# A change to a kernel

A Trainium2 kernel in raw Bass. Each change is traced through the code before it is run; then its result is given, and at the end why.

## The inputs

From the reference program:

~~~python
kernel_name = 'mk_decoder_preln_d1_seqx_r4_fce3a7'
~~~

The reference program's inputs, by name, type and shape:

~~~text
x: float32 [4, 512, 512]
ctx_1024: float32 [4, 512, 256]
L0_attn_g_norm: float32 [512]
L0_attn_Wq: float32 [512, 2048]
L0_attn_Wkv: float32 [512, 256]
L0_attn_Wout: float32 [2048, 512]
L0_attn_g_out: float32 [512]
L0_xattn_in_proj_w: float32 [512, 256]
L0_xattn_conv_w: float32 [512, 4]
L0_xattn_conv_b: float32 [512]
L0_xattn_x_proj_w: float32 [48, 512]
L0_xattn_dt_proj_w: float32 [512, 16]
L0_xattn_dt_proj_b: float32 [512]
L0_xattn_A_log: float32 [512, 16]
L0_xattn_D: float32 [512]
L0_ffn_gate_weight: float32 [32, 512]
L0_ffn_gate_up_proj: float32 [32, 384, 512]
L0_ffn_down_proj: float32 [32, 512, 192]
L0_ffn_layer_alpha: float32 []
~~~

## The kernel

This version passes the check below. Parts that the changes do not touch are left out, as marked.

~~~python
from contextlib import ExitStack
import numpy as np
import concourse.bass as bass
from concourse import mybir
F32 = mybir.dt.float32
F32R = mybir.dt.float32r
I32 = mybir.dt.int32
U32 = mybir.dt.uint32
ALU = mybir.AluOpType
ACT = mybir.ActivationFunctionType
AX = mybir.AxisListType.X
P = 128
NB, T, D = 4, 512, 512
TT, KT = T // P, D // P
H, DH = 16, 128
G = H // 4
GROUP = 4 * DH
DM, DI, DS, DC, DR = 256, 512, 16, 4, 16
ET, MT = DI // P, DM // P
XD = DR + 2 * DS
NE, INTER, TOPK, TAU = 32, 192, 8, 0.05
NTOK = NB * T
CAP = NTOK
MIN_BLK = 2
QUAD = 4
LIST_COLS = NE + 1
# ... lines 27 to 33 stand in the diff
N_RAW, N_SPLIT = 4, 4
W_PARTS = ((0, W_EXP * 3 // 10), (W_EXP * 3 // 10, W_EXP))
# ... lines 36 to 45 left out
C_ID, C_TRI, C_ONE = 0, P, 2 * P
C_BASE, C_REV, C_TOK = 3 * P, 3 * P + NE, 3 * P + 2 * NE
C_BLK = C_TOK + NB * TT
C_ROW, C_ADD = C_BLK + 2, C_BLK + 4
# ... lines 50 to 55 stand in the diff
    def __init__(self, jobs, norms, job0, norm0, step0):
        self.jobs, self.norms, self.job0, self.norm0, self.step0, self.steps = jobs, norms, job0, norm0, step0, 0
# ... lines 58 to 66 left out
def constants():
# ... lines 68 to 73 left out
    c[:, C_REV:C_REV + NE] = NE - np.arange(NE)[None, :]
    c[:, C_TOK:C_BLK] = p[:, None] + P * np.arange(NB * TT)[None, :]
    blk = p[:, None] + P * np.arange(2)[None, :]
# ... lines 77 to 83 stand in the diff
    with ctx:
        def sb(name, shape, dt=F32):
            return ctx.enter_context(nc.sbuf_tensor(name, shape, dt))
        def sem(name):
# ... lines 88 to 94 stand in the diff
        wq_dram = dram("wq_dram", [G, P, 2, KT, GROUP])
        lists = dram("lists", [LIST_ROWS, LIST_COLS])
        xf_dram = dram("xf_dram", [NTOK, D])
# ... lines 98 to 100 left out
        entry = sb("entry", [P, TT, LIST_COLS])
        slot = sb("slot", [P, TT, 8], I32)
        carry = sb("carry", [P, NE])
        row_n = sb("row_n", [P, NE])
        const = sb("const", [P, C_ALL])
        ident, tri, ones = const[:, C_ID:C_ID + P], const[:, C_TRI:C_TRI + P], const[:, C_ONE:C_ONE + P]
        stage_a = ExitStack()
        def sb(name, shape, dt=F32):
            return stage_a.enter_context(nc.sbuf_tensor(name, shape, dt))
# ... lines 110 to 115 stand in the diff
        g_norm = sb("g_norm", [P, KT])
        g_out = sb("g_out", [P, D])
        conv_w = sb("conv_w", [P, ET, DC])
        conv_b = sb("conv_b", [P, ET])
        dt_b = sb("dt_b", [P, ET])
# ... lines 121 to 150 stand in the diff
        wq_raw = o_t[:].rearrange("p h t -> p (h t)").rearrange("p (k n) -> p k n", k=KT)
        wkv_raw = b_bc[:].rearrange("p i t -> p (i t)").rearrange("p (k n) -> p k n", k=KT)
# ... lines 153 to 173 left out
        def sb(name, shape, dt=F32):
            return ctx.enter_context(nc.sbuf_tensor(name, shape, dt))
        w_raw = sb("w_raw", [P, N_RAW, W_EXP])
# ... lines 177 to 185 stand in the diff
        ht_lo = sb("ht_lo", [P, P], F32R)
        y_ring = sb("y_ring", [P, QUAD, D])
        nb_i, nb_f, cum_f, before_f = sb("nb_i", [P, NE], I32), sb("nb_f", [P, NE]), sb("cum_f", [P, NE]), sb("before_f", [P, NE])
# ... lines 189 to 191 left out
        tab = sb("tab", [P, T_LAST + 1], I32)
        blocks = sb("blocks", [1, 6 * P], I32)
        S = {n: sem(n) for n in """
            w_in_sb x_in xfirst_in ctx_in bc_written bc_in0 bc_in1 wkv_in wq_in wq_out0 wq_out1 wq_out2 wq_out3 wq_in0 wq_in1 wout_in0 wout_in1 wout_in2 wout_in3 x2_out
            inp_ps xT_ps kv_ps kT_ps qp_ps qT_ps s_ps pv_ps oT_ps xd_ps dt_ps wout_used op_ps yT_ps fT_ps lg_ps rank_ps
            neg_a_ok act_step rs_ln rs_seed xpad_ok xnT_ok ksq_ok v_ok kT_ok wqhi_ok wkvhi_ok u_ok xd_ok dt_ev sp_e sp_ln qss_ok qT_ok
            exp_ok dA_ok oT_ok sz_ok fT_ok rexp_ok
# ... lines 199 to 209 stand in the diff
        INPUTS_IN_LAST_GROUP = {1: DS - 3}
        block = ctx.enter_context(nc.Block())
        def wait_apart(eng, semaphore, value):
            if isinstance(value, int):
                eng.wait_ge(semaphore, value)
                return
            count = eng.to_reg(value)
            eng.wait_ge(S["w_in_sb"], 16 * N_W)
            eng.wait_ge(semaphore, count)
# ... lines 219 to 227 stand in the diff
            row(NB - 1, row_places(NB - 1, True), True)
        def gate_up_w(w, e):
            return w[:, bass.ds(e % N_SPLIT, 1), 0:GU_COLS].rearrange("p o (k n) -> p (o k) n", k=KT)
        def down_w(w, e):
            return w[:, bass.ds(e % N_SPLIT, 1), GU_COLS:].rearrange("p o (r d) -> p (o r) d", r=2)
        def part_w(w, e, part, ring):
            return w[:, bass.ds(e % ring, 1), W_PARTS[part][0]:W_PARTS[part][1]].rearrange("p o n -> p (o n)")
        @block.sync
        def _(sp):
            def load_ctx(r):
                sp.dma_start(ctx_t[:], a["ctx_t"][bass.ds(r * DM, DM), :].rearrange("(m p) l -> p m l", p=P)).then_inc(S["ctx_in"], 16)
                sp.dma_start(w_in, a["w_in_t"].rearrange("(m p) e -> p m e", p=P)).then_inc(S["ctx_in"], 16)
# ... lines 240 to 290 left out
            def row(b, at, last):
# ... lines 292 to 312 left out
                sp.dma_start(out[bass.ds(b * T, T), :].rearrange("(t p) d -> p t d", p=P), x_sb[:]).then_inc(S["x2_out"], 16)
                wait_apart(sp, S["xf_ok"], b * TT + TT)
                sp.dma_start(xf_dram[bass.ds(b * T, T), :].rearrange("(t p) d -> p t d", p=P), xf[:]).then_inc(S["xf_out"], 16)
                if not last:
# ... lines 317 to 340 stand in the diff
        def _(pe):
            def transpose(out, src):
                return pe.transpose(out, src, ident)
            pe.wait_ge(S["w_in_sb"], 16 * N_W)
            def norm_transposes(r, first, ks):
# ... lines 346 to 351 left out
                for k in ks:
                    if k >= 2:
                        pe.wait_ge(S["xlo_ok"], r * KT + k - 1)
                    for t in range(TT):
                        mm = transpose(bank_q[k % 2][:, t * P:(t + 1) * P], norm[:, t, k * P:(k + 1) * P])
                    mm.then_inc(S["xT_ps"], 1)
            def scan_input(r, first, e):
# ... lines 359 to 363 left out
                for m in range(MT):
                    mm = pe.matmul(bank_q[e % 2][:], w_in[:, m, e * P:(e + 1) * P], ctx_t[:, m, :], start=(m == 0), stop=(m == MT - 1))
                mm.then_inc(S["inp_ps"], 1)
            def keys_values(r, first):
# ... lines 368 to 373 left out
                for t in range(TT):
                    tile = slice(t * P, (t + 1) * P)
                    dst = bank_t[t // 2][:, (t % 2) * 2 * DH:(t % 2 + 1) * 2 * DH]
                    for k in range(KT):
                        pe.matmul(dst, xn_hi[:, k, tile], wkv_hi[:, k, :], start=(k == 0), stop=False)
                        pe.matmul(dst, xn_hi[:, k, tile], wkv_lo[:, k, :], start=False, stop=False)
                        mm = pe.matmul(dst, xn_lo[:, k, tile], wkv_hi[:, k, :], start=False, stop=(k == KT - 1))
                    mm.then_inc(S["kv_ps"], 1)
            def scan_params(r, first):
# ... lines 383 to 386 left out
                for e in range(ET):
                    mm = pe.matmul(bank_t[1][0:XD, :], w_x[:, e, :], state[:, e, :], start=(e == 0), stop=(e == ET - 1))
# ... lines 389 to 509 left out
            def logits(b):
# ... lines 511 to 518 left out
                for t in range(TT):
                    for k in range(KT):
                        mm = pe.matmul(bank_o[0][:, t * NE:(t + 1) * NE], end_s[:, k, t * P:(t + 1) * P], w_gate[:, k, :], start=(k == 0), stop=(k == KT - 1))
                mm.then_inc(S["lg_ps"], 1)
            def ranks(b, last):
# ... lines 524 to 528 left out
                for t in range(TT - 1):
                    mm = pe.matmul(bank_t[0][:, (t + 1) * NE:TT * NE], ones, r["act"][:, t:t + 1, :].to_broadcast([P, TT - 1 - t, NE]),
# ... lines 531 to 545 left out
            def row(b, at, last):
# ... lines 547 to 580 left out
                if not last:
# ... lines 582 to 585 left out
                    pe.wait_ge(S["lgs_ok"], b + 1)
# ... lines 587 to 595 stand in the diff
                mm = pe.matmul(row, cols_f[:, i:i + 1], ident, start=True, stop=True)
            mm.then_inc(S["rows_ps"], 1)
# ... lines 598 to 613 stand in the diff
                for k in range(2):
                    mm = transpose(ht_bank[:, k * P:(k + 1) * P], h_sb[:, k * P:(k + 1) * P])
                mm.then_inc(S["ht_ps"], 1)
            def down(blk, e):
                hi, lo = down_w(w_hi, e), down_w(w_lo, e)
                pe.wait_ge(S["htlo_ok"], blk * 2 + 2)
                pe.wait_ge(S["yb_ok"], blk)
                pe.matmul(y_bank[:], ht_hi[:, 0:P], hi[:, 0, :], start=True, stop=False)
                pe.matmul(y_bank[:], ht_hi[:, 0:P], lo[:, 0, :], start=False, stop=False)
                pe.matmul(y_bank[:], ht_lo[:], hi[:, 0, :], start=False, stop=False)
# ... lines 624 to 646 stand in the diff
            quad(last_quad, True)
        @block.scalar
        def _(act):
            def rs_seed(job, src, scale, eps, w=4):
                act.activation(rs_l[:, 0:w], src, ACT.Ln, scale=scale, bias=eps).then_inc(S["rs_ln"], 1)
                act.wait_ge(S["rs_ln"], job + 1)
                act.activation(rs_y[:, 0:w], rs_l[:, 0:w], ACT.Exp, scale=-0.5).then_inc(S["rs_seed"], 1)
# ... lines 654 to 725 left out
            def decays(r, n):
                act.wait_ge(S["scan_ok"], r * DS + n)
                for e in range(ET):
                    act.activation(dA3[:, e, 1:], delta[:, e, 1:], ACT.Exp,
                                   scale=neg_a[:, bass.ds(n, 1), e:e + 1].rearrange("p a c -> p (a c)")).then_inc(S["dA_ok"], 1)
# ... lines 731 to 733 left out
            def head(r, h, group, j, last_group, at):
# ... lines 735 to 738 left out
                def divide():
                    act.wait_ge(S["oT_ps"], r * H + h)
                    for t in range(TT):
                        act.wait_ge(S["den_ok"], r * H * 2 + h * 2 + (t // 2 + 1))
                        act.activation(o_s[:, t, :], bank_o[t // 2][:, (t % 2) * (DH + 1):(t % 2) * (DH + 1) + DH], ACT.Copy,
                                       scale=den[:, t:t + 1]).then_inc(S["o_ok"], 1)
# ... lines 745 to 765 left out
                if j == 0:
                    act.wait_ge(S["slot_ok"], r)
                act.wait_ge(S["oT_ps"], r * H + h + 1)
                act.activation(o_t[:, bass.ds(h, 1), :].rearrange("p a t -> p (a t)"), bank_t[1][:], ACT.Copy).then_inc(S["oT_ok"], 1)
# ... lines 770 to 773 left out
                elif j in INPUTS_IN_LAST_GROUP:
                    decays(r, INPUTS_IN_LAST_GROUP[j])
# ... lines 776 to 785 stand in the diff
            act.wait_ge(S["w_in_sb"], 16 * N_W)
            act.activation(neg_a[:], neg_a[:], ACT.Exp).then_inc(S["act_step"], 1)
            act.wait_ge(S["act_step"], 1)
            act.activation(neg_a[:], neg_a[:], ACT.Identity, scale=-1.0).then_inc(S["neg_a_ok"], 1)
# ... lines 790 to 794 left out
            act.activation(wkv_hi[:], wkv_raw, ACT.Copy).then_inc(S["wkvhi_ok"], 1)
# ... lines 796 to 815 left out
            def row(b, at, last):
# ... lines 817 to 827 left out
                if last:
# ... lines 829 to 835 stand in the diff
                    scan_u(b + 1)
# ... lines 837 to 846 left out
                for t in range(TT):
                    act.activation(end_s[:, t, :], x_sb[:, t, :], ACT.Silu, scale=rs_r[:, t:t + 1], bias=z_bias[:, t:t + 1]).then_inc(S["sz_ok"], 1)
# ... lines 849 to 854 left out
                for k in range(KT):
                    act.wait_ge(S["fT_ps"], b * KT + k + 1)
                    act.activation(end_s[:, k, :], bank_o[k % 2][:], ACT.Copy).then_inc(S["fT_ok"], 1)
# ... lines 858 to 863 left out
                if not last:
                    q_transposed(b + 1, 0, 0)
# ... lines 866 to 878 stand in the diff
            def ht(blk):
# ... lines 880 to 901 stand in the diff
                if loads:
                    act.wait_ge(S["wlo_ok"], e * 2 + 2)
                    load_part(e + 4, 0)
# ... lines 905 to 911 stand in the diff
                    split(e + 3, 1)
                if loads:
# ... lines 914 to 920 stand in the diff
            expert(NE - 4, True, False)
# ... lines 922 to 925 left out
        def _(dve):
            chain = S["chain"]
            def newton(job, src, scale, eps, w=4):
                n = job * 4
                dve.wait_ge(S["rs_seed"], job + 1)
                dve.tensor_scalar(rs_x[:, 0:w], src, scale, eps, ALU.mult, ALU.add).then_inc(S["nw"], 1)
# ... lines 932 to 954 left out
                def link(ins, apart=False, wait=True):
                    at.steps += 1
                    ins.then_inc(chain, 1)
                    if not wait:
                        return
                    if apart:
                        wait_apart(dve, chain, at.step0 + at.steps)
                    else:
                        dve.wait_ge(chain, at.step0 + at.steps)
# ... lines 964 to 1038 left out
            def head(r, h, group, j, last_group, at):
# ... lines 1040 to 1067 left out
                if not last_group:
                    state_input(r, h + 1, ((j + 1) % 2, group * 2 + (j + 1) // 2))
# ... lines 1070 to 1075 stand in the diff
            dve.wait_ge(S["w_in_sb"], 16 * N_W)
            convolution(0, link)
            norm_lo(0, range(2))
            dve.wait_ge(S["wkvhi_ok"], 1)
            dve.tensor_tensor(wkv_lo[:], wkv_raw, wkv_hi[:].bitcast(F32), ALU.subtract).then_inc(S["wkvlo_ok"], 1)
# ... lines 1081 to 1096 left out
            def row(b, at, last):
# ... lines 1098 to 1106 left out
                for n in range(DS - 2, DS):
                    state_input(b, n, (n % 2, n // 2))
# ... lines 1109 to 1114 stand in the diff
                    for t in range(2):
                        q_norm(b + 1, 0, t, at.job(f"q{t}"))
                    deltas(b + 1, link)
                    k_rest(b + 1)
                norm_stats(at, "o", lambda t: (bank_o + bank_s)[t][:], ready=lambda t: dve.wait_ge(S["op_ps"], b * TT + t + 1))
                for t in range(TT):
                    dve.scalar_tensor_tensor(out=end_s[:, t, :], in0=(bank_o + bank_s)[t][:], scalar=mv[:, t, 0:1], in1=g_out[:],
                                             op0=ALU.subtract, op1=ALU.mult).then_inc(S["on_ok"], 1)
                dve.wait_ge(S["x_in"], b * 16 + 16)
                for t in range(TT):
                    dve.wait_ge(S["on_ok"], b * TT + t + 1)
                    dve.scalar_tensor_tensor(out=x_sb[:, t, :], in0=end_s[:, t, :], scalar=rs_r[:, t:t + 1], in1=x_sb[:, t, :],
                                             op0=ALU.mult, op1=ALU.add).then_inc(S["x1_ok"], 1)
# ... lines 1128 to 1134 left out
                for t in range(TT):
                    dve.wait_ge(S["yT_ps"], b * TT + t + 1)
                    dve.tensor_tensor(x_sb[:, t, :], x_sb[:, t, :], bank_s[t % 2][:], ALU.add).then_inc(S["x2_ok"], 1)
                norm_stats(at, "f", lambda t: x_sb[:, t, :], ready=lambda t: dve.wait_ge(S["x2_ok"], b * TT + t + 1))
# ... lines 1139 to 1145 stand in the diff
                    q_norm(b + 1, 0, 3, at.job("q3"))
                wide = lambda t: t[:].unsqueeze(2).to_broadcast([P, TT, NE])
                exp_row = lambda c: const[:, c:c + NE].unsqueeze(1).to_broadcast([P, TT, NE])
                tt, ts = dve.tensor_tensor, dve.tensor_scalar
                red = lambda dst, src, op, wait=True: link(dve.tensor_reduce(r1[dst][:].unsqueeze(2), src, AX, op), wait=wait)
# ... lines 1151 to 1153 left out
                tt(r["lg"][:], logits, wide(r1["mx"]), ALU.subtract).then_inc(S["lgs_ok"], 1)
# ... lines 1155 to 1198 left out
                ts(slot[:], s8[:], -1.0, float(BIG), ALU.mult, ALU.add).then_inc(S["slot_ok"], 1)
                dve.wait_ge(S["slot_ok"], b + 1)
                link(dve.tensor_reduce(row_n[:].unsqueeze(2), r["act"][:].rearrange("p t e -> p e t"), AX, ALU.add))
                tt(carry[:], carry[:], row_n[:], ALU.add).then_inc(S["carry_ok"], 1)
# ... lines 1203 to 1216 stand in the diff
            dve.wait_ge(S["cnt_ps"], 1)
            step(dve.tensor_scalar(nb_i[:], counts, float((MIN_BLK - 1) * P + 1), float(P - 1), ALU.max, ALU.add))
# ... lines 1219 to 1233 left out
            step(dve.tensor_tensor(cols_f[:, 0:2], at_f[:], const[:, C_ROW:C_ADD], ALU.add))
            step(dve.tensor_tensor(past_f[:], each_blk(before_f), blk_no, ALU.is_equal))
# ... lines 1236 to 1254 stand in the diff
                dve.tensor_tensor(h_sb[:, 0:P], silu_g[:, 0:P], gu_bank[:, INTER:INTER + P], ALU.mult).then_inc(S["h_ok"], 1)
                twice = lambda t: t.unsqueeze(1).to_broadcast([P, 2, half])
                dve.tensor_tensor(h_sb[:, P:].rearrange("p (o c) -> p o c", o=2), twice(silu_g[:, P:]), twice(gu_bank[:, INTER + P:2 * INTER]),
                                  ALU.mult).then_inc(S["h_ok"], 1)
            def ht(blk):
                half = P // 2
# ... lines 1261 to 1293 stand in the diff
            expert(NE - 1, False, True)
        @block.gpsimd
        def _(pool):
# ... lines 1297 to 1301 left out
            def send(t, k, sent):
                pool.indirect_dma_start(out=lists, out_offset=bass.IndirectOffsetOnAxis(ap=slot[:, t, k:k + 1].bitcast(U32), axis=0),
                                        in_=entry[:, t, :], in_offset=None, bounds_check=LIST_ROWS - 1, oob_is_err=False).then_inc(sent, 16)
# ... lines 1305 to 1324 left out
            def send_last(ks):
                for k in ks:
                    for t in range(TT):
                        send(t, k, S[f"sent{k}"])
            def get(r):
                pool.indirect_dma_start(out=x_blk[:, r, :], out_offset=None, in_=xf_dram,
                                        in_offset=bass.IndirectOffsetOnAxis(ap=get_ids[:, r:r + 1].bitcast(U32), axis=0),
                                        bounds_check=NTOK - 1, oob_is_err=False).then_inc(S[f"blk_in{r}"], 16)
# ... lines 1333 to 1362 stand in the diff
    gu = gate_up.transpose(0, 2, 1).reshape(NE, KT, P, 2 * INTER).transpose(0, 2, 1, 3).reshape(NE, P, GU_COLS)
# ... lines 1364 to 1391 left out
~~~

## The check

Each version is built for the chip and then run in the instruction-level simulator with its race detector on. The run must end, and the outputs must be finite and agree with the reference within bounds. A version can fail by a data race, a semaphore race, a deadlock, NaN or inf, wrong values, a read of memory that it has not written, or a refusal by the build. The simulator fills memory that was never written with NaN and refuses most reads of bytes that still belong to an earlier tile.

## Change 1, to the kernel above

~~~diff
--- before.py
+++ after.py
@@ -27,7 +27,7 @@
 LIST_ROWS = (NE + 1) * CAP
 BIG = 1 << 17
 SENT = TT * TOPK * 16
-T_MORE, T_BEFORE, T_LAST = 0, NE, 2 * NE
+T_MORE, T_LAST = 0, NE
 B_ROW, B_LANDED, B_EXPERT = 0, 2 * P, 4 * P
 GU_COLS = KT * 2 * INTER
 W_EXP = GU_COLS + 2 * D
@@ -50,6 +50,7 @@
 C_ALL = C_ADD + 2
 PADS = CAP // P
 EXP_BLK = NTOK // P + QUAD - 1
+N_META = 2 * QUAD
 MAX_BLK = (NTOK * TOPK // P + MIN_BLK * NE + QUAD - 1) // QUAD * QUAD
 ADDED0 = 3 * 16
 class Places:
@@ -77,7 +78,8 @@
     c[:, C_BLK:C_ROW] = blk
     c[:, C_ROW:C_ADD] = blk * P
     c[:, C_ADD:C_ALL] = ADDED0 + 16 * ((blk + 1) // 2 - 1)
-    c[:, C_ALL + NE::LIST_COLS] = NTOK + (p[:, None] * PADS + np.arange(PADS)[None, :]) % P
+    tokens = NTOK + (p[:, None] * PADS + np.arange(PADS)[None, :]) % P
+    c[:, C_ALL + NE::LIST_COLS] = tokens.astype(np.int32).view(np.float32)
     return c
 def decoder_layer(nc, a):
     ctx = ExitStack()
@@ -88,7 +90,8 @@
             return ctx.enter_context(nc.semaphore(name))
         def dram(name, shape):
             return nc.dram_tensor(name, shape, F32, kind="Internal").ap()
-        bank = [ctx.enter_context(nc.psum_tensor(f"bank{i}", [P, 512], F32)) for i in range(8)]
+        pair = ctx.enter_context(nc.psum_tensor("pair", [P, 2, 512], F32))
+        bank = [pair[:, i, :] for i in range(2)] + [ctx.enter_context(nc.psum_tensor(f"bank{i}", [P, 512], F32)) for i in range(2, 8)]
         bank_q, bank_s, bank_o, bank_t = bank[0:2], bank[2:4], bank[4:6], bank[6:8]
         bank_qT = [bank_t[0], bank_q[0], bank_t[0], bank_q[1]]
         bc_dram = dram("bc_dram", [NB, 2 * DS, T])
@@ -110,6 +113,30 @@
         wq = sb("wq", [P, 2, KT, GROUP], F32R)
         wkv_hi, wkv_lo = sb("wkv_hi", [P, KT, 2 * DH], F32R), sb("wkv_lo", [P, KT, 2 * DH], F32R)
         xn_hi, xn_lo = sb("xn_hi", [P, KT, T], F32R), sb("xn_lo", [P, KT, T], F32R)
+        k_t = sb("k_t", [P, T])
+        k_hi, k_lo = sb("k_hi", [P, T], F32R), sb("k_lo", [P, T], F32R)
+        q_s = sb("q_s", [P, TT, 4, DH])
+        q_t = sb("q_t", [P, 2, T])
+        q_hi, q_lo = sb("q_hi", [P, 2, T], F32R), sb("q_lo", [P, 2, T], F32R)
+        probs = sb("probs", [P, KT, T])
+        delta = sb("delta", [P, ET, T])
+        du = sb("du", [P, ET, T])
+        decay = sb("decay", [P, ET * (T + DC - 1)])
+        x_pad = decay[:, :].rearrange("p (e t) -> p e t", e=ET)
+        dA = decay[:, 0:ET * T]
+        dA3 = dA.rearrange("p (e t) -> p e t", e=ET)
+        dbu = sb("dbu", [P, ET, T])
+        b_bc = sb("b_bc", [P, 2, T])
+        c_bc = sb("c_bc", [P, 2, T])
+        v_aug = sb("v_aug", [P, TT, DH + 1])
+        o_s = sb("o_s", [P, TT, DH])
+        k_n = o_s
+        x_dbl = sb("x_dbl", [XD, T])
+        junk = sb("junk", [P, 4, DH], mybir.dt.bfloat16)
+        wout = sb("wout", [P, 4, D])
+        o_t = sb("o_t", [P, H, T])
+        y = sb("y", [P, ET, T])
+        state = sb("state", [P, ET, T])
         w_x = sb("w_x", [P, ET, XD])
         w_dt = sb("w_dt", [DR, DI])
         w_gate = sb("w_gate", [P, KT, NE])
@@ -121,30 +148,6 @@
         d_skip = sb("d_skip", [P, ET])
         neg_a = sb("neg_a", [P, DS, ET])
         alpha = sb("alpha", [P, 1])
-        k_t = sb("k_t", [P, T])
-        k_hi, k_lo = sb("k_hi", [P, T], F32R), sb("k_lo", [P, T], F32R)
-        v_aug = sb("v_aug", [P, TT, DH + 1])
-        q_s = sb("q_s", [P, TT, 4, DH])
-        q_t = sb("q_t", [P, 2, T])
-        q_hi, q_lo = sb("q_hi", [P, 2, T], F32R), sb("q_lo", [P, 2, T], F32R)
-        probs = sb("probs", [P, KT, T])
-        o_s = sb("o_s", [P, TT, DH])
-        k_n = o_s
-        o_t = sb("o_t", [P, H, T])
-        wout = sb("wout", [P, 4, D])
-        delta = sb("delta", [P, ET, T])
-        du = sb("du", [P, ET, T])
-        y = sb("y", [P, ET, T])
-        decay = sb("decay", [P, ET * (T + DC - 1)])
-        x_pad = decay[:, :].rearrange("p (e t) -> p e t", e=ET)
-        dA = decay[:, 0:ET * T]
-        dA3 = dA.rearrange("p (e t) -> p e t", e=ET)
-        dbu = sb("dbu", [P, ET, T])
-        state = sb("state", [P, ET, T])
-        b_bc = sb("b_bc", [P, 2, T])
-        c_bc = sb("c_bc", [P, 2, T])
-        x_dbl = sb("x_dbl", [XD, T])
-        junk = sb("junk", [P, 4, DH], mybir.dt.bfloat16)
         norm = probs
         x_first = q_s[:].rearrange("p t j d -> p t (j d)")
         ctx_t, w_in = q_t, xf[:, 0:MT, :]
@@ -177,9 +180,9 @@
         w_hi = sb("w_hi", [P, N_SPLIT, W_EXP], F32R)
         w_lo = sb("w_lo", [P, N_SPLIT, W_EXP], F32R)
         x_blk = sb("x_blk", [P, QUAD, D])
-        meta = sb("meta", [P, MAX_BLK + EXP_BLK + QUAD + 1, LIST_COLS])
+        meta = sb("meta", [P, N_META, NE])
         get_ids, add_ids = sb("get_ids", [P, QUAD], I32), sb("add_ids", [P, QUAD], I32)
-        xt_hi, xt_lo = sb("xt_hi", [P, KT, P], F32R), sb("xt_lo", [P, KT, P], F32R)
+        xt_hi, xt_lo = sb("xt_hi", [P, 2, KT, P], F32R), sb("xt_lo", [P, 2, KT, P], F32R)
         silu_g = sb("silu_g", [P, INTER])
         h_sb = sb("h_sb", [P, 2 * P])
         ht_hi = sb("ht_hi", [P, 2 * P], F32R)
@@ -199,11 +202,11 @@
             dve_step bn_ok ag_ok nw ln_a ln_x wqlo_ok wkvlo_ok xlo_ok klo_ok qlo_ok conv_ok kn_ok q_ok scan_ok bc_free o_ok on_ok x1_ok zr_ok ys_ok x2_ok xf_ok dbu_ok den_ok y_ok chain
             lgs_ok act_ok slot_ok
             lists_in xf_out sent sent0 sent1 sent2 sent3 sent4 sent5 sent6 sent7
-            w_in meta_in blk_in0 blk_in1 blk_in2 blk_in3
+            w_in0 w_in1 get_in0 get_in1 get_in2 get_in3 add_in0 add_in1 add_in2 add_in3 blk_in0 blk_in1 blk_in2 blk_in3
             cnt_ps xt_ps gu_ps ht_ps y_ps
             whi_ok xthi_ok silu_ok hthi_ok yb_ok
             cnt_step blank_ok tab_ok cols_ok rows_ps rows_ok wlo_ok xtlo_ok h_ok htlo_ok
-            carry_ok ids_ok added0 added1
+            carry_ok added0 added1
             """.split()}
         N_W = 12
         STATES_IN_LAST_GROUP = {0: DS - 4, 2: DS - 3}
@@ -219,9 +222,8 @@
         def wq_stored(eng):
             for g in range(G):
                 eng.wait_ge(S[f"wq_out{g}"], 2 * 16)
-        def span(eng, e):
-            return (eng.value_load(tab[0:1, bass.ds(e, 1)], min_val=MIN_BLK - 1, max_val=EXP_BLK - 1),
-                    eng.value_load(tab[0:1, bass.ds(e + T_BEFORE, 1)], min_val=0, max_val=MAX_BLK))
+        def more_blocks(eng, e):
+            return eng.value_load(tab[0:1, bass.ds(e + T_MORE, 1)], min_val=MIN_BLK - 1, max_val=EXP_BLK - 1)
         def each_row(eng, row):
             with eng.Fori(0, NB - 1) as b:
                 row(b, row_places(b, False), False)
@@ -317,24 +319,39 @@
                     wait_apart(sp, S["x2_out"], b * 16 + 16)
                     load_x(b + 1)
             each_row(sp, row)
-            def load_quad(q):
-                rows = [sp.value_load(blocks[0:1, bass.ds(q * QUAD + (B_ROW + i), 1)], min_val=0, max_val=LIST_ROWS - P) for i in range(QUAD)]
-                if not (isinstance(q, int) and q == 0):
-                    wait_apart(sp, S["meta_in"], q * (QUAD * 16))
-                for i in range(QUAD):
-                    sp.dma_start(meta[:, bass.ds(q * QUAD + i, 1), :].rearrange("p o c -> p (o c)"), lists[bass.ds(rows[i], P), :]).then_inc(S["meta_in"], 16)
+            def list_row(q, r):
+                return sp.value_load(blocks[0:1, bass.ds(q * QUAD + (B_ROW + r), 1)], min_val=0, max_val=LIST_ROWS - P)
+            def load_get(q, r, row):
+                sp.dma_start(meta[:, bass.ds((q * QUAD + r) % N_META, 1), :].rearrange("p o c -> p (o c)"), lists[bass.ds(row, P), 0:NE]).then_inc(S[f"get_in{r}"], 16)
+                sp.dma_start(get_ids[:, r:r + 1], lists[bass.ds(row, P), NE:].bitcast(I32)).then_inc(S[f"get_in{r}"], 16)
+            def load_add(r, row):
+                sp.dma_start(add_ids[:, r:r + 1], lists[bass.ds(row, P), NE:].bitcast(I32)).then_inc(S[f"add_in{r}"], 16)
             sp.wait_ge(S["rows_ok"], 2)
             last_quad = sp.value_load(tab[0:1, T_LAST:T_LAST + 1], min_val=NE * MIN_BLK // QUAD - 1, max_val=MAX_BLK // QUAD - 1)
             sp.wait_ge(S["sent"], (NB - 1) * SENT)
-            early = TOPK * MIN_BLK // QUAD
-            for q in range(early):
-                for k in range(QUAD // MIN_BLK * q, QUAD // MIN_BLK * (q + 1)):
-                    sp.wait_ge(S[f"sent{k}"], TT * 16)
+            def load_quad(q, early=False):
+                for r in range(QUAD):
+                    if early and r % MIN_BLK == 0:
+                        sp.wait_ge(S[f"sent{(q * QUAD + r) // MIN_BLK}"], TT * 16)
+                    row = list_row(q, r)
+                    first = early and q == 0
+                    if not first:
+                        wait_apart(sp, S[f"blk_in{r}"], q * 16)
+                    load_get(q, r, row)
+                    if first:
+                        load_add(r, row)
+                    elif not (early and q == 1 and r < QUAD - 1):
+                        behind = (r + 1) % QUAD
+                        aq = q if r == QUAD - 1 else q - 1
+                        row = list_row(aq, behind)
+                        wait_apart(sp, S[f"added{behind % 2}"], aq * 32 + (ADDED0 + (behind // 2 - 1) * 16))
+                        load_add(behind, row)
+            for q in range(TOPK * MIN_BLK // QUAD):
+                load_quad(q, True)
+            with sp.Fori(TOPK * MIN_BLK // QUAD, last_quad + 2) as q:
                 load_quad(q)
-            with sp.Fori(early, last_quad + 2) as q:
-                load_quad(q)
-            wait_apart(sp, S["meta_in"], last_quad * (QUAD * 16) + 2 * QUAD * 16)
-            sp.wait_ge(S["w_in"], NE * 2 * 16)
+            for part in range(2):
+                sp.wait_ge(S[f"w_in{part}"], NE * 16)
             sp.wait_ge(S["x2_out"], NB * 16)
             sp.wait_ge(S["xf_out"], NB * 16)
         @block.tensor
@@ -587,9 +604,9 @@
                     weighted_values(b + 1, 0)
                 ranks(b, last)
             each_row(pe, row)
-            xt_bank, gu_bank, ht_bank, y_bank = bank_q[0], bank_s[0], bank_s[1], bank_o[0]
+            gu_bank, ht_bank, y_bank = bank_s[0], bank_s[1], bank_o[0]
             pe.wait_ge(S["carry_ok"], NB)
-            pe.matmul(bank_q[1][:, 0:NE], ones, carry[:], start=True, stop=True).then_inc(S["cnt_ps"], 1)
+            pe.matmul(ht_bank[:, 0:NE], ones, carry[:], start=True, stop=True).then_inc(S["cnt_ps"], 1)
             pe.wait_ge(S["cols_ok"], 1)
             for i in range(6):
                 row = bank_t[1][0:1, i * P:(i + 1) * P] if i < 4 else bank_t[0][0:1, (i - 4) * P:(i - 3) * P]
@@ -598,16 +615,16 @@
             def xt(q, r):
                 wait_apart(pe, S[f"blk_in{r}"], q * 16 + 16)
                 for k in range(KT):
-                    mm = transpose(xt_bank[:, k * P:(k + 1) * P], x_blk[:, r, k * P:(k + 1) * P])
+                    mm = transpose(pair[:, r % 2, k * P:(k + 1) * P], x_blk[:, r, k * P:(k + 1) * P])
                 mm.then_inc(S["xt_ps"], 1)
-            def gate_up(blk, e):
+            def gate_up(blk, e, parity):
                 hi, lo = gate_up_w(w_hi, e), gate_up_w(w_lo, e)
                 pe.wait_ge(S["wlo_ok"], e * 2 + 2)
                 pe.wait_ge(S["xtlo_ok"], blk + 1)
                 for k in range(KT):
-                    pe.matmul(gu_bank[:, 0:2 * INTER], xt_hi[:, k, :], hi[:, k, :], start=(k == 0), stop=False)
-                    pe.matmul(gu_bank[:, 0:2 * INTER], xt_hi[:, k, :], lo[:, k, :], start=False, stop=False)
-                    mm = pe.matmul(gu_bank[:, 0:2 * INTER], xt_lo[:, k, :], hi[:, k, :], start=False, stop=(k == KT - 1))
+                    pe.matmul(gu_bank[:, 0:2 * INTER], xt_hi[:, parity, k, :], hi[:, k, :], start=(k == 0), stop=False)
+                    pe.matmul(gu_bank[:, 0:2 * INTER], xt_hi[:, parity, k, :], lo[:, k, :], start=False, stop=False)
+                    mm = pe.matmul(gu_bank[:, 0:2 * INTER], xt_lo[:, parity, k, :], hi[:, k, :], start=False, stop=(k == KT - 1))
                 mm.then_inc(S["gu_ps"], 1)
             def ht(blk):
                 pe.wait_ge(S["h_ok"], blk * 2 + 2)
@@ -624,23 +641,34 @@
                 pe.matmul(y_bank[:], ht_hi[:, P:], hi[:, 1, :], start=False, stop=False)
                 pe.matmul(y_bank[:], ht_hi[0:P // 2, P:], lo[0:P // 2, 1, :], start=False, stop=True).then_inc(S["y_ps"], 1)
             def quad(q, last):
-                es = [pe.value_load(blocks[0:1, bass.ds(q * QUAD + (B_EXPERT + i), 1)], min_val=0, max_val=NE - 1) for i in range(QUAD + 1)]
+                es = [pe.snap(e_now, min_val=0, max_val=NE - 1), pe.snap(e_next, min_val=0, max_val=NE - 1)]
                 for r in range(QUAD):
                     blk = q * QUAD + r
                     ends = last and r == QUAD - 1
                     if not ends:
-                        gate_up(blk + 1, es[r + 1])
-                        xt(q + (r + 2) // QUAD, (r + 2) % QUAD)
+                        gate_up(blk + 1, es[r + 1], (r + 1) % 2)
+                        xt(q + (r + 3) // QUAD, (r + 3) % QUAD)
+                    wait_apart(pe, S[f"added{r % 2}"], q * 32 + (ADDED0 + (r // 2 - 1) * 16))
                     down(blk, es[r])
                     if not ends:
+                        es.append(expert_of(q, r + 2))
                         ht(blk + 1)
+                if not last:
+                    pe.reg_mov(e_now, es[QUAD])
+                    pe.reg_mov(e_next, es[QUAD + 1])
+            def expert_of(q, r):
+                return pe.value_load(blocks[0:1, bass.ds(q * QUAD + (B_EXPERT + r), 1)], min_val=0, max_val=NE - 1)
             pe.wait_ge(S["tab_ok"], 1)
             pe.wait_ge(S["rows_ok"], 2)
             last_quad = pe.value_load(tab[0:1, T_LAST:T_LAST + 1], min_val=NE * MIN_BLK // QUAD - 1, max_val=MAX_BLK // QUAD - 1)
-            first = pe.value_load(blocks[0:1, B_EXPERT:B_EXPERT + 1], min_val=0, max_val=NE - 1)
+            e_now, e_next = pe.alloc_register("e_now"), pe.alloc_register("e_next")
+            first = expert_of(0, 0)
+            pe.reg_mov(e_now, first)
+            pe.reg_mov(e_next, expert_of(0, 1))
             xt(0, 0)
-            gate_up(0, first)
+            gate_up(0, first, 0)
             xt(0, 1)
+            xt(0, 2)
             ht(0)
             with pe.Fori(0, last_quad) as q:
                 quad(q, False)
@@ -776,10 +804,11 @@
                 if not last_group and j == 0:
                     scaled(0)
             def load_part(e, part):
-                if not (isinstance(e, int) and e + part == 0):
-                    act.wait_ge(S["w_in"], (e * 2 + part) * 16)
                 act.dma_start(part_w(w_raw, e, part, N_RAW),
-                              a["w_exp"][bass.ds(e, 1), :, W_PARTS[part][0]:W_PARTS[part][1]].rearrange("o p n -> (o p) n")).then_inc(S["w_in"], 16)
+                              a["w_exp"][bass.ds(e, 1), :, W_PARTS[part][0]:W_PARTS[part][1]].rearrange("o p n -> (o p) n")).then_inc(S[f"w_in{part}"], 16)
+            def split(e, part):
+                act.wait_ge(S[f"w_in{part}"], e * 16 + 16)
+                act.activation(part_w(w_hi, e, part, N_SPLIT), part_w(w_raw, e, part, N_RAW), ACT.Copy).then_inc(S["whi_ok"], 1)
             at = first_places()
             norm_seed(at, "ln1")
             norm_seed(at, "ln2")
@@ -829,7 +858,12 @@
                     act.wait_ge(S["qp_ps"], NB * H)
                     for e in range(4):
                         for part in range(2):
+                            if e > 0:
+                                act.wait_ge(S[f"w_in{part}"], e * 16)
                             load_part(e, part)
+                    for e in range(3):
+                        for part in range(2):
+                            split(e, part)
                 if not last:
                     keys_values(b + 1, at)
                     scan_input(b + 1)
@@ -866,13 +900,11 @@
                     q_transposed(b + 1, 0, 2)
                     exps(b + 1, 0)
             each_row(act, row)
-            xt_bank, gu_bank, ht_bank, y_bank = bank_q[0], bank_s[0], bank_s[1], bank_o[0]
-            def split(e, part):
-                act.wait_ge(S["w_in"], (e * 2 + part + 1) * 16)
-                act.activation(part_w(w_hi, e, part, N_SPLIT), part_w(w_raw, e, part, N_RAW), ACT.Copy).then_inc(S["whi_ok"], 1)
+            gu_bank, ht_bank, y_bank = bank_s[0], bank_s[1], bank_o[0]
             def xt(blk):
-                act.wait_ge(S["xt_ps"], blk + 1)
-                act.activation(xt_hi[:], xt_bank[:].rearrange("p (k t) -> p k t", k=KT), ACT.Copy).then_inc(S["xthi_ok"], 1)
+                wait_apart(act, S["xt_ps"], blk + 1)
+                act.activation(xt_hi[:, bass.ds(blk % 2, 1)].rearrange("p o k t -> p (o k t)"), pair[:, bass.ds(blk % 2, 1), :].rearrange("p o n -> p (o n)"),
+                               ACT.Copy).then_inc(S["xthi_ok"], 1)
             def silu(blk):
                 act.wait_ge(S["gu_ps"], blk + 1)
                 act.activation(silu_g[:], gu_bank[:, 0:INTER], ACT.Silu).then_inc(S["silu_ok"], 1)
@@ -880,22 +912,19 @@
                 act.wait_ge(S["ht_ps"], blk + 1)
                 act.activation(ht_hi[:], ht_bank[:, 0:2 * P], ACT.Copy).then_inc(S["hthi_ok"], 1)
             def weigh(blk, e):
-                wait_apart(act, S["added0"], (blk // 2) * 16 + (ADDED0 - 16))
-                wait_apart(act, S["added1"], ((blk + 1) // 2) * 16 + (ADDED0 - 32))
-                act.activation(add_ids[:, bass.ds(blk % QUAD, 1)], meta[:, bass.ds(blk, 1), NE:].rearrange("p o c -> p (o c)"), ACT.Copy)
                 wait_apart(act, S["y_ps"], blk + 1)
                 act.activation(y_ring[:, bass.ds(blk % QUAD, 1), :].rearrange("p o d -> p (o d)"), y_bank[:], ACT.Copy,
-                               scale=meta[:, bass.ds(blk, 1), bass.ds(e, 1)].rearrange("p o c -> p (o c)")).then_inc(S["yb_ok"], 1)
-            act.wait_ge(S["slot_ok"], NB)
-            for e in range(3):
-                for part in range(2):
-                    split(e, part)
+                               scale=meta[:, bass.ds(blk % N_META, 1), bass.ds(e, 1)].rearrange("p o c -> p (o c)")).then_inc(S["yb_ok"], 1)
             act.wait_ge(S["tab_ok"], 1)
+            more_now, blk_now = act.alloc_register("more_now"), act.alloc_register("blk_now")
+            act.reg_mov(more_now, more_blocks(act, 0))
+            act.reg_mov(blk_now, 0)
             xt(0)
             silu(0)
             xt(1)
+            xt(2)
             def expert(e, splits, loads, last=False):
-                more, c = span(act, e)
+                more, c = act.snap(more_now, min_val=MIN_BLK - 1, max_val=EXP_BLK - 1), act.snap(blk_now, min_val=0, max_val=MAX_BLK)
                 ht(c)
                 if splits:
                     split(e + 3, 0)
@@ -905,7 +934,7 @@
                 with act.Fori(0, more) as k:
                     blk = c + k
                     silu(blk + 1)
-                    xt(blk + 2)
+                    xt(blk + 3)
                     weigh(blk, e)
                     ht(blk + 1)
                 if splits:
@@ -914,7 +943,9 @@
                     load_part(e + 4, 1)
                 if not last:
                     silu(c + more + 1)
-                    xt(c + more + 2)
+                    xt(c + more + 3)
+                    act.reg_mov(more_now, more_blocks(act, e + 1))
+                    act.reg_mov(blk_now, c + more + 1)
                 weigh(c + more, e)
             with act.Fori(0, NE - 4) as e:
                 expert(e, True, True)
@@ -1070,6 +1101,10 @@
                 elif j in INPUTS_IN_LAST_GROUP:
                     n = INPUTS_IN_LAST_GROUP[j]
                     state_input(r, n, (n % 2, n // 2))
+            def split(e, part):
+                dve.wait_ge(S["whi_ok"], e * 2 + (part + 1))
+                dve.tensor_tensor(part_w(w_lo, e, part, N_SPLIT), part_w(w_raw, e, part, N_RAW), part_w(w_hi, e, part, N_SPLIT).bitcast(F32),
+                                  ALU.subtract).then_inc(S["wlo_ok"], 1)
             at = first_places()
             link = linked(at)
             first_norms(0, at)
@@ -1109,6 +1144,11 @@
                     state_scan(b, n)
                     state_product(b, n, n % 2)
                     state_sum(b, n)
+                if last:
+                    dve.wait_ge(S["oT_ok"], NB * H)
+                    for e in range(2):
+                        for part in range(2):
+                            split(e, part)
                 if not last:
                     keys(b + 1, at)
                     convolution(b + 1, link)
@@ -1139,7 +1179,7 @@
                 for t in range(TT):
                     apply(t, xf[:, t, :], x_sb[:, t, :]).then_inc(S["xf_ok"], 1)
                 wait_apart(dve, S["sent"], b * SENT)
-                link(dve.tensor_copy(entry[:, :, NE:], const[:, bass.ds(b * TT + C_TOK, TT)].unsqueeze(2)))
+                link(dve.tensor_copy(entry[:, :, NE:].bitcast(I32), const[:, bass.ds(b * TT + C_TOK, TT)].unsqueeze(2)))
                 if not last:
                     skip(b + 1)
                     state_input(b + 1, 0, (0, 0))
@@ -1203,14 +1243,14 @@
                 dve.wait_ge(S["carry_ok"], b + 1)
                 assert last or at.steps == ROW_STEPS, at.steps
             each_row(dve, row)
-            xt_bank, gu_bank, ht_bank = bank_q[0], bank_s[0], bank_s[1]
+            gu_bank, ht_bank = bank_s[0], bank_s[1]
             steps = [0]
             def step(ins):
                 steps[0] += 1
                 ins.then_inc(S["cnt_step"], 1)
                 dve.wait_ge(S["cnt_step"], steps[0])
             dve.memset(x_blk[:], 0.0).then_inc(S["blank_ok"], 1)
-            counts = bank_q[1][:, 0:NE]
+            counts = ht_bank[:, 0:NE]
             last_nb, last_cum = nb_f[:, NE - 1:NE], cum_f[:, NE - 1:NE]
             each_blk = lambda v: v[:].unsqueeze(1).to_broadcast([P, 2, NE])
             blk_no = const[:, C_BLK:C_ROW].unsqueeze(2).to_broadcast([P, 2, NE])
@@ -1236,19 +1276,16 @@
             step(dve.tensor_reduce(at_f[:].unsqueeze(2), past_f[:], AX, ALU.add))
             dve.scalar_tensor_tensor(out=cols_f[:, 2:4], in0=at_f[:], scalar=16.0, in1=const[:, C_ADD:C_ALL], op0=ALU.mult, op1=ALU.add).then_inc(S["cols_ok"], 1)
             step(dve.tensor_scalar(tab[:, T_MORE:T_MORE + NE], nb_f[:], -1.0, None, ALU.add))
-            step(dve.tensor_copy(tab[:, T_BEFORE:T_BEFORE + NE], before_f[:]))
             dve.tensor_scalar(tab[:, T_LAST:], last_cum, 1.0 / QUAD, -1.0, ALU.mult, ALU.add).then_inc(S["tab_ok"], 1)
             dve.wait_ge(S["tab_ok"], 1)
             dve.wait_ge(S["rows_ps"], 1)
             dve.tensor_copy(blocks[:, 0:4 * P], bank_t[1][0:1, :]).then_inc(S["rows_ok"], 1)
             dve.tensor_copy(blocks[:, 4 * P:], bank_t[0][0:1, 0:2 * P]).then_inc(S["rows_ok"], 1)
-            def split(e, part):
-                dve.wait_ge(S["whi_ok"], e * 2 + (part + 1))
-                dve.tensor_tensor(part_w(w_lo, e, part, N_SPLIT), part_w(w_raw, e, part, N_RAW), part_w(w_hi, e, part, N_SPLIT).bitcast(F32),
-                                  ALU.subtract).then_inc(S["wlo_ok"], 1)
             def xt(blk):
-                dve.wait_ge(S["xthi_ok"], blk + 1)
-                dve.tensor_tensor(xt_lo[:], xt_bank[:].rearrange("p (k t) -> p k t", k=KT), xt_hi[:].bitcast(F32), ALU.subtract).then_inc(S["xtlo_ok"], 1)
+                wait_apart(dve, S["xthi_ok"], blk + 1)
+                flat = lambda x: x[:, bass.ds(blk % 2, 1)].rearrange("p o k t -> p (o k t)")
+                dve.tensor_tensor(flat(xt_lo), pair[:, bass.ds(blk % 2, 1), :].rearrange("p o n -> p (o n)"), flat(xt_hi).bitcast(F32),
+                                  ALU.subtract).then_inc(S["xtlo_ok"], 1)
             def hidden(blk):
                 half = P // 2
                 dve.wait_ge(S["silu_ok"], blk + 1)
@@ -1261,33 +1298,30 @@
                 dve.wait_ge(S["hthi_ok"], blk + 1)
                 dve.tensor_tensor(ht_lo[:], ht_bank[:, 0:P], ht_hi[:, 0:P].bitcast(F32), ALU.subtract).then_inc(S["htlo_ok"], 1)
                 dve.tensor_tensor(ht_hi[half:, P:], ht_bank[half:, P:2 * P], ht_hi[half:, P:].bitcast(F32), ALU.subtract).then_inc(S["htlo_ok"], 1)
-                next_ids(blk)
-            def next_ids(blk):
-                wait_apart(dve, S["meta_in"], (blk // QUAD) * (QUAD * 16) + 2 * QUAD * 16)
-                dve.tensor_copy(get_ids[:, bass.ds(blk % QUAD, 1)], meta[:, bass.ds(blk + QUAD, 1), NE:].rearrange("p o c -> p (o c)")).then_inc(S["ids_ok"], 1)
-            for e in range(2):
-                for part in range(2):
-                    split(e, part)
-            dve.wait_ge(S["meta_in"], QUAD * 16)
-            dve.tensor_copy(get_ids[:], meta[:, 0:QUAD, NE:].rearrange("p o c -> p (o c)")).then_inc(S["ids_ok"], 1)
+            more_now, blk_now = dve.alloc_register("more_now"), dve.alloc_register("blk_now")
+            dve.reg_mov(more_now, more_blocks(dve, 0))
+            dve.reg_mov(blk_now, 0)
             xt(0)
             hidden(0)
             xt(1)
+            xt(2)
             def expert(e, splits, last=False):
-                more, c = span(dve, e)
+                more, c = dve.snap(more_now, min_val=MIN_BLK - 1, max_val=EXP_BLK - 1), dve.snap(blk_now, min_val=0, max_val=MAX_BLK)
                 ht(c)
                 if splits:
                     split(e + 2, 0)
                 with dve.Fori(0, more) as k:
                     blk = c + k
                     hidden(blk + 1)
-                    xt(blk + 2)
+                    xt(blk + 3)
                     ht(blk + 1)
                 if splits:
                     split(e + 2, 1)
                 if not last:
                     hidden(c + more + 1)
-                    xt(c + more + 2)
+                    xt(c + more + 3)
+                    dve.reg_mov(more_now, more_blocks(dve, e + 1))
+                    dve.reg_mov(blk_now, c + more + 1)
             with dve.Fori(0, NE - 2) as e:
                 expert(e, True)
             expert(NE - 2, False)
@@ -1333,30 +1367,51 @@
             def add(r):
                 pool.indirect_dma_start(out=out, out_offset=bass.IndirectOffsetOnAxis(ap=add_ids[:, r:r + 1].bitcast(U32), axis=0),
                                         in_=y_ring[:, r, :], in_offset=None, compute_op=ALU.add).then_inc(S[f"added{r % 2}"], 16)
-            wait_apart(pool, S["slot_ok"], NB)
+            def get_next(q, r):
+                far = r + QUAD + 2
+                fq, fr = far // QUAD, far % QUAD
+                wait_apart(pool, S[f"get_in{fr}"], q * 32 + (fq * 32 + 32))
+                wait_apart(pool, S["xt_ps"], q * QUAD + (far - QUAD + 1))
+                get(fr)
+            def add_next(q, r):
+                landed = pool.value_load(blocks[0:1, bass.ds(q * QUAD + (B_LANDED + r), 1)], min_val=ADDED0 - 16, max_val=ADDED0 + MAX_BLK * 8)
+                wait_apart(pool, S[f"add_in{r}"], q * 16 + 16)
+                wait_apart(pool, S[f"added{r % 2}"], q * 32 + (ADDED0 + (r // 2) * 16))
+                wait_apart(pool, S[f"added{(r + 1) % 2}"], landed)
+                wait_apart(pool, S["yb_ok"], q * QUAD + (r + 1))
+                add(r)
+            pool.wait_ge(S["slot_ok"], NB)
             send_last(range(0, 2))
             pool.wait_ge(S["xf_out"], NB * 16)
             pool.wait_ge(S["blank_ok"], 1)
-            send_last(range(2, 4))
-            pool.wait_ge(S["ids_ok"], 1)
+            pool.wait_ge(S["rows_ok"], 2)
+            for r in range(2):
+                pool.wait_ge(S[f"get_in{r}"], 32)
+                get(r)
+            send_last(range(2, 3))
+            for r in range(2, QUAD):
+                pool.wait_ge(S[f"get_in{r}"], 32)
+                get(r)
+            send_last(range(3, 4))
+            for r in range(2):
+                get_next(-1, r + 2)
+            last_quad = pool.value_load(tab[0:1, T_LAST:T_LAST + 1], min_val=NE * MIN_BLK // QUAD - 1, max_val=MAX_BLK // QUAD - 1)
+            pool.wait_ge(S["x2_out"], NB * 16)
+            for q in range(2):
+                for r in range(QUAD):
+                    if r % 2 == 0 and q * 2 + r // 2 + 3 in range(4, TOPK):
+                        k = q * 2 + r // 2 + 3
+                        send_last(range(k, k + 1))
+                    get_next(q, r)
+                    add_next(q, r)
+            with pool.Fori(2, last_quad) as q:
+                for r in range(QUAD):
+                    get_next(q, r)
+                    add_next(q, r)
             for r in range(QUAD):
-                get(r)
-                send_last(range(TOPK // 2 + r, TOPK // 2 + r + 1))
-            pool.wait_ge(S["rows_ok"], 2)
-            pool.wait_ge(S["x2_out"], NB * 16)
-            last_quad = pool.value_load(tab[0:1, T_LAST:T_LAST + 1], min_val=NE * MIN_BLK // QUAD - 1, max_val=MAX_BLK // QUAD - 1)
-            with pool.Fori(0, last_quad + 1) as q:
-                for r in range(QUAD):
-                    blk = q * QUAD + r
-                    wait_apart(pool, S["ids_ok"], blk + 2)
-                    get(r)
-                    landed = pool.value_load(blocks[0:1, bass.ds(blk + B_LANDED, 1)], min_val=ADDED0 - 16, max_val=ADDED0 + MAX_BLK * 8)
-                    wait_apart(pool, S[f"added{r % 2}"], q * 32 + (ADDED0 + r // 2 * 16))
-                    wait_apart(pool, S[f"added{(r + 1) % 2}"], landed)
-                    wait_apart(pool, S["yb_ok"], blk + 1)
-                    add(r)
+                add_next(last_quad, r)
             for r in range(QUAD):
-                wait_apart(pool, S[f"blk_in{r}"], last_quad * 16 + 32)
+                wait_apart(pool, S[f"blk_in{r}"], last_quad * 16 + (32 if r < 2 else 16))
             for parity in range(2):
                 wait_apart(pool, S[f"added{parity}"], last_quad * 32 + (ADDED0 + 32))
 def expert_weights(gate_up, down):
~~~

### Trace

1. The hunks, in order.
- Constants: T_BEFORE goes, T_LAST becomes NE, N_META = 8 is added, and the pad tokens become int32 bits.
- PSUM: banks 0 and 1 become one tensor `pair`.
- SBUF: the stage_a tensors are reordered. `meta` shrinks to [P, 8, NE], and xt_hi and xt_lo gain a parity axis.
- Semaphores: w_in0/1, get_in0..3 and add_in0..3 replace w_in, meta_in and ids_ok.
- Helpers: `more_blocks` replaces `span`.
- SP: the list loads are rewritten.
- PE: counts move to ht_bank, xt runs three blocks ahead, down waits on added, and experts are held in registers.
- ACT: early splits move into the last row, and `weigh` drops its add_ids copy.
- DVE: early splits, an int32 token column, and next_ids goes.
- Pool: the tail is rewritten into get_next, add_next and a new placement of send_last.

2. Is a `meta` slot overwritten while still in use? SP writes slot blk % 8, whose last reader is `weigh(blk-8)`.
- At the preceding SP step, `load_add` for block blk-4 waits on `aq * 32 + (ADDED0 + (behind // 2 - 1) * 16)`.
- For block 8, that step is (q=1, r=3): behind = 0 and aq = 1, so added0 >= 32 + 48 - 16 = 64. This is add(0) complete.
- add(0) was issued after yb_ok >= 1, so weigh(0) has read slot 0.
- For block 9, the step (2, 0) waits for added1 >= 64, which is add(1).
- The generic trip has the same offset, so the slot is free each time.

3. Are the id columns safe?
- get_ids[:, r] is rewritten after `wait_apart(sp, S[f"blk_in{r}"], q * 16)`, which is the full count of the previous gather in that column.
- add_ids column `behind` is rewritten after the add four blocks earlier has landed.
- Each get_in gets two DMAs and the wait asks for both: for block 4, `get_next(-1, 2)` has far = 8, fr = 0, and waits for -32 + 96 = 64, which is two loads of 32.
- The Trainium skill's DMA page says that only the full increment means all data landed. No waiter here accepts a partial total, and the next load to the column is held by the gather itself.

4. Does the transpose pipeline keep its parities apart?
- PE writes `pair[:, (r + 3) % 2]` for blk+3 after `gate_up(blk + 1)`, which waited for xtlo_ok >= blk + 2. DVE has then read that bank for blk+1.
- ACT rewrites xt_hi of that parity after `silu(blk + 1)`, which waits on gu_ps, so PE has consumed it.
- DVE's xt_lo write follows xthi_ok, which carries the same order.
- At the start, xt(2) follows gate_up(0), which waited for xtlo_ok >= 1.

5. Does `y_ring` keep its guard now that `weigh` has no added wait? For block 4 (q=1, r=0), PE waits for added0 >= 32 + 48 - 16 = 64 before down(4). ACT's weigh(4) waits on y_ps >= 5. Slot 0 is rewritten only after add(0).

6. The early splits.
- Each w tensor takes 4 * 2560 * 4 = 40 KiB per partition. Parts of stage_a's layout and of the ACT and DVE rows are left out, so the exact overlays cannot be formed fully.
- DVE's splits sit after the last scan and `dve.wait_ge(S["oT_ok"], NB * H)`. ACT's follow the qp_ps wait and its own earlier stream.
- In the printed lines w_in{part} has one load outstanding at a time: load e waits for e * 16 first. Nothing printed here breaks.

7. The count matmul moves to ht_bank, and DVE reads `counts = ht_bank[:, 0:NE]`. PE's first ht(0) comes after `pe.wait_ge(S["tab_ok"], 1)`, by which time DVE has finished with the counts. This closes.

8. Which `sentK` does SP wait for? `for q in range(TOPK * MIN_BLK // QUAD)` is range(4) with early set. At r = 0 and r = 2 it waits for `S[f"sent{(q * QUAD + r) // MIN_BLK}"]` >= TT * 16 = 64.
- q=0: sent0, sent1.
- q=1: sent2, sent3.
- q=2: sent4, sent5.
- q=3: sent6, then at r=2 (12 + 2) // 2 = 7, so sent7.

9. Which k does Pool send? `send_last(range(0, 2))` gives 0 and 1, then `range(2, 3)` gives 2 and `range(3, 4)` gives 3. The unrolled loop `for q in range(2)` uses k = q * 2 + r // 2 + 3 when that lies in range(4, 8).
- q=0, r=0: 3, outside the range, nothing sent.
- q=0, r=2: 4.
- q=1, r=0: 5.
- q=1, r=2: 6.
- Value 7 needs q=2, r=0, but the unrolled loop ends at q=1. `pool.Fori(2, last_quad)` contains only get_next and add_next.

10. Could sent7 be raised elsewhere? The removed code sent k = 4 + r for r in 0..3, which included 7. In the printed lines only `send_last` raises the numbered semaphores: `send(t, k, S[f"sent{k}"])`. The helper bodies before it are partly left out, but the printed calls pass k up to 6 only. The k = 7 scatter is gone with the removed block, so the eighth choice of the last row's tokens is not put in a list either.

11. Does SP reach that wait?
- Its earlier waits are met. Sends 0..3 precede Pool's waits for blocks 4 and 5, and k=4 goes out at (0, 2) before the get of block 8.
- At (0, 2) get_next wants block 8, SP (2, 0). SP waits there for sent4, just issued, and before it at (1, 3) for add(0), which Pool issued at (0, 0).
- k=5 goes out at (1, 0) before the get of block 10, SP (2, 2), which needs sent5. k=6 goes out at (1, 2) before block 12, SP (3, 0), which needs sent6.
- (1, 3) gets block 13, SP (3, 1). SP then comes to (3, 2) and waits for sent7 >= 64, which stays at 0.

12. Who stalls with it? Pool enters Fori at q=2, r=0 with far = 6, fq = 1, fr = 2. It waits for get_in2 >= 64 + 64 = 128, which is four loads. Columns r=2 of q = 0, 1, 2 give 96, and the fourth is the load held behind sent7. last_quad is at least 15, so the loop always runs. Pool stops, PE's xt(14) never gets blk_in2, and ACT and DVE drain behind it. No engine can raise sent7.

13. Weighing. The buffer rings, parities and id columns close in steps 2 to 5 and 7. The overlays of step 6 are only partly visible and show no fault. The missing k = 7 send is independent of data and schedule: SP would wait for ever at block 14. Wrong values from the missing choice would never be reached, since the run should not end. The forecast is a hang.

Verdict before the run: it deadlocks (chance of passing: 3 in 100).

### Result

The version was refused by the build.

~~~text
ValueError: Your last dimension for lists ap.ap=[[33, 128]] isn't contiguous! This results in O(n) DMAs for 1 element each. Fix or silence with `dma_start(..., allow_slow_non_contiguous=True)` or `with nc.allow_non_contiguous_dma(reason=...)`, which add [1, 1] padding
  line 237, in decoder_layer: @block.sync
  line 350, in _: load_quad(q, True)
  line 340, in load_quad: load_get(q, r, row)
  line 326, in load_get: sp.dma_start(get_ids[:, r:r + 1], lists[bass.ds(row, P), NE:].bitcast(I32)).then_inc(S[f"get_in{r}"], 16)
~~~

## Trying a fix

The build objects to the DRAM side of a load in `load_get`: `lists[bass.ds(row, P), NE:]` keeps one column of rows that are `LIST_COLS` = 33 elements apart, hence `[[33, 128]]`, 128 runs of one element. The change set this off by replacing whole-row loads followed by an engine copy with direct loads of column `NE`. `load_add` has the same source. This repair reads contiguous rows without silencing the check. Landing each whole row in a column-private id slot does so and leaves column indices static for Pool; reading ids from `meta` would need a slot that depends on the quad. Steps 8 to 12 of the trace also hold: no call sends k = 7, because the unrolled Pool loop stops at q = 1. Its `range(4, TOPK)` guard fits three trips, and q=2, r=0 supplies 7 before block 14 is fetched.

~~~diff
--- before.py
+++ after.py
@@ -182,5 +182,5 @@
         x_blk = sb("x_blk", [P, QUAD, D])
         meta = sb("meta", [P, N_META, NE])
-        get_ids, add_ids = sb("get_ids", [P, QUAD], I32), sb("add_ids", [P, QUAD], I32)
+        get_ids, add_ids = sb("get_ids", [P, QUAD, LIST_COLS], I32), sb("add_ids", [P, QUAD, LIST_COLS], I32)
         xt_hi, xt_lo = sb("xt_hi", [P, 2, KT, P], F32R), sb("xt_lo", [P, 2, KT, P], F32R)
         silu_g = sb("silu_g", [P, INTER])
@@ -324,7 +324,7 @@
             def load_get(q, r, row):
                 sp.dma_start(meta[:, bass.ds((q * QUAD + r) % N_META, 1), :].rearrange("p o c -> p (o c)"), lists[bass.ds(row, P), 0:NE]).then_inc(S[f"get_in{r}"], 16)
-                sp.dma_start(get_ids[:, r:r + 1], lists[bass.ds(row, P), NE:].bitcast(I32)).then_inc(S[f"get_in{r}"], 16)
+                sp.dma_start(get_ids[:, r, :], lists[bass.ds(row, P), :].bitcast(I32)).then_inc(S[f"get_in{r}"], 16)
             def load_add(r, row):
-                sp.dma_start(add_ids[:, r:r + 1], lists[bass.ds(row, P), NE:].bitcast(I32)).then_inc(S[f"add_in{r}"], 16)
+                sp.dma_start(add_ids[:, r, :], lists[bass.ds(row, P), :].bitcast(I32)).then_inc(S[f"add_in{r}"], 16)
             sp.wait_ge(S["rows_ok"], 2)
             last_quad = sp.value_load(tab[0:1, T_LAST:T_LAST + 1], min_val=NE * MIN_BLK // QUAD - 1, max_val=MAX_BLK // QUAD - 1)
@@ -1363,8 +1363,8 @@
             def get(r):
                 pool.indirect_dma_start(out=x_blk[:, r, :], out_offset=None, in_=xf_dram,
-                                        in_offset=bass.IndirectOffsetOnAxis(ap=get_ids[:, r:r + 1].bitcast(U32), axis=0),
+                                        in_offset=bass.IndirectOffsetOnAxis(ap=get_ids[:, r, NE:].bitcast(U32), axis=0),
                                         bounds_check=NTOK - 1, oob_is_err=False).then_inc(S[f"blk_in{r}"], 16)
             def add(r):
-                pool.indirect_dma_start(out=out, out_offset=bass.IndirectOffsetOnAxis(ap=add_ids[:, r:r + 1].bitcast(U32), axis=0),
+                pool.indirect_dma_start(out=out, out_offset=bass.IndirectOffsetOnAxis(ap=add_ids[:, r, NE:].bitcast(U32), axis=0),
                                         in_=y_ring[:, r, :], in_offset=None, compute_op=ALU.add).then_inc(S[f"added{r % 2}"], 16)
             def get_next(q, r):
@@ -1398,5 +1398,5 @@
             last_quad = pool.value_load(tab[0:1, T_LAST:T_LAST + 1], min_val=NE * MIN_BLK // QUAD - 1, max_val=MAX_BLK // QUAD - 1)
             pool.wait_ge(S["x2_out"], NB * 16)
-            for q in range(2):
+            for q in range(3):
                 for r in range(QUAD):
                     if r % 2 == 0 and q * 2 + r // 2 + 3 in range(4, TOPK):
@@ -1405,5 +1405,5 @@
                     get_next(q, r)
                     add_next(q, r)
-            with pool.Fori(2, last_quad) as q:
+            with pool.Fori(3, last_quad) as q:
                 for r in range(QUAD):
                     get_next(q, r)
~~~

Each id load now reads 33 adjacent elements per row, with the same DMA counts and column guards. The id tensors grow from 32 to 1056 bytes per partition, far below what `meta` gave up. Pool now sends k = 4 to 7 once each, and `last_quad` is at least 15, so the shifted loop stays valid. Remaining risks are the partly visible overlays behind the early splits, moved addresses after the id tensors, and a later fault the refusal hid. Chance of passing: 72 in 100.

The patched version failed with a semaphore race.

~~~text
SemaphoreRace: The program ends on core 0 but no engine of the core is ordered after these semaphore increments. Wait for each on core 0 before the program ends (a plain Pool drain also waits for Pool's own DMAs):
  semaphore $207 get_in3: SP (I-1072) (incremented it to 560), SP (I-1073) (incremented it to 576)
  semaphore $208 add_in0: SP (I-1093) (incremented it to 288)
~~~

### A second try, on top of the first

The first fault is gone: the build accepts the loads, and the run reaches its end, so the added k = 7 send holds too. A fault they hid now shows. SP's generic loop runs to quad `last_quad + 1`, but Pool's last `get_next` fetches block 4 * last_quad + 5, column 1. Nobody awaits the final loads of `get_in2` and `get_in3`; the former is likely covered by the awaited `add_in3` load behind it. The r=3 trip also loads column 0 for an add that never comes. With `last_quad` = 16 there are 18 loads: 18 * 32 = 576 and 18 * 16 = 288, as reported. The change dropped SP's closing `meta_in` wait, which covered such surplus loads. SP needs it back per column: (last_quad + 2) * 32 and (last_quad + 2) * 16.

~~~diff
--- before.py
+++ after.py
@@ -351,4 +351,7 @@
             with sp.Fori(TOPK * MIN_BLK // QUAD, last_quad + 2) as q:
                 load_quad(q)
+            for r in range(2, QUAD):
+                wait_apart(sp, S[f"get_in{r}"], last_quad * 32 + 64)
+            wait_apart(sp, S["add_in0"], last_quad * 16 + 32)
             for part in range(2):
                 sp.wait_ge(S[f"w_in{part}"], NE * 16)
~~~

The three waits ask for exactly the totals that SP's own loads reach, so none can hang: each load is already issued by then, after guards the last run satisfied. Columns 0 and 1 of `get_in` and columns 1 to 3 of `add_in` are awaited by Pool. The report listed no other semaphore. What remains is a value error that the end-of-program report came before. Chance of passing: 88 in 100.

The patched version passed the check.

The run confirms the patched version as a whole in the simulator; it was not run on a chip, and no run tested a hunk alone. It cures the fault. The whole-row id loads satisfy the build without an allowance, the third unrolled trip supplies the k = 7 send, and the closing waits order SP's last loads before the end of the program. It gives up the one-column loads: each id load moves 33 columns for one that is used. On the SBUF side such a load still has 128 runs, one per partition, so the repair makes the runs longer and not fewer. The `get_in2` wait was not asked for by the report.

## Why change 1 failed

The rule that decides the refusal comes from the message: in a raw Bass kernel like this one, the last dimension of a `dma_start` has to be contiguous unless the kernel explicitly allows otherwise, in the call or by `nc.allow_non_contiguous_dma`. The Trainium skill's DMA page gives the cost behind it: a strided last dimension lowers to one descriptor per element. The addressed words were the intended ones, so the objection is to the form of the access and not to values. Before the change every list load took full rows.

The refusal hid two more faults. A wait for a count needs every increment up to it to be issued, and the removed Pool code issued all four of the later scatters. And each DMA's increment has to be ordered before the end of the program by some engine's wait (or, for Pool's own DMAs, a plain Pool drain). SP's loop runs to quad `last_quad + 1`. Of that quad Pool gathers only columns 0 and 1, so the `get_ids` loads of columns 2 and 3 and the last `add_ids` load of column 0 have no consumer to wait for them. The old closing wait on `meta_in` had covered them; the change retired that semaphore without giving its successors the same wait.

On a chip. The build refuses this version, so no program exists and nothing reaches a chip.

The trace in hindsight. What step 3 says of the waits recounts correctly, but it left two gaps. It followed the semaphores of the new `get_ids` and `add_ids` loads and never formed the access pattern of their DRAM operand, although LIST_COLS = NE + 1 is printed and the removed line with its full row `lists[bass.ds(rows[i], P), :]` showed the contrast. It also looked at the consumers inside the loops and not at the last trip of SP's loop, whose surplus loads have none.

Steps 8 to 12 recount correctly. The hang was not run in the failing version, because the build stopped first; the patched version adds the missing send as part of a third unrolled trip. Step 13 ranked the hang first without weighing refusals by the builder, which come before any run.

To carry over. When a change narrows a DMA from whole rows to a single column, write out the step and count of what is left. A last dimension that steps by the row pitch costs one descriptor per element, and in a raw Bass kernel like this one the builder refuses it without an explicit allowance. When a change splits a semaphore, find for each new one what orders its last increment before the end of the program, prefetches past the end included: a wait on it, or a wait on something that is ordered after it.
